# A change to a kernel

A Trainium2 kernel in raw Bass for eight cores. Each change is traced through the code before it is run; then its result is given, and at the end why.

## The inputs

From the reference program:

~~~python
kernel_name = 'mk_conv_attn_hybrid_d2_conv_nhwc256_r4_cf2033'
~~~

The reference program's inputs, by name, type and shape, before any split over the cores:

~~~text
x: float32 [8, 56, 56, 64]
L0_conv_W: float32 [64, 64]
L1_attn_g_ffn1: float32 [64]
L1_attn_b_ffn1: float32 [64]
L1_attn_g_mhsa: float32 [64]
L1_attn_b_mhsa: float32 [64]
L1_attn_g_conv: float32 [64]
L1_attn_b_conv: float32 [64]
L1_attn_g_ffn2: float32 [64]
L1_attn_b_ffn2: float32 [64]
L1_attn_g_out: float32 [64]
L1_attn_b_out: float32 [64]
L1_attn_f1_ng: float32 [64]
L1_attn_f1_nb: float32 [64]
L1_attn_f1_w1: float32 [256, 64]
L1_attn_f1_b1: float32 [256]
L1_attn_f1_w2: float32 [64, 256]
L1_attn_f1_b2: float32 [64]
L1_attn_f2_ng: float32 [64]
L1_attn_f2_nb: float32 [64]
L1_attn_f2_w1: float32 [256, 64]
L1_attn_f2_b1: float32 [256]
L1_attn_f2_w2: float32 [64, 256]
L1_attn_f2_b2: float32 [64]
L1_attn_a_ng: float32 [64]
L1_attn_a_nb: float32 [64]
L1_attn_qkv_w: float32 [192, 64]
L1_attn_qkv_b: float32 [192]
L1_attn_rel_w: float32 [4, 16]
L1_attn_out_w: float32 [64, 64]
L1_attn_out_b: float32 [64]
L1_attn_c_ng: float32 [64]
L1_attn_c_nb: float32 [64]
L1_attn_pw1_w: float32 [128, 64]
L1_attn_pw1_b: float32 [128]
L1_attn_dw_w: float32 [64, 31]
L1_attn_dw_b: float32 [64]
L1_attn_bn_g: float32 [64]
L1_attn_bn_b: float32 [64]
L1_attn_pw2_w: float32 [64, 64]
L1_attn_pw2_b: float32 [64]
L1_ffn_gate_w: float32 [64, 16]
L1_ffn_gate_b: float32 [16]
L1_ffn_w1: float32 [16, 64, 128]
L1_ffn_w2: float32 [16, 64, 128]
L1_ffn_w3: float32 [16, 128, 64]
~~~

## The kernel

This version passes the check below. Parts that the changes do not touch are left out, as marked.

~~~python
from contextlib import ExitStack
import math
import numpy as np
import concourse.bass as bass
from concourse import mybir
from concourse.alu_op_type import AluOpType as ALU
ACT = mybir.ActivationFunctionType
AX = mybir.AxisListType
F32 = mybir.dt.float32
F16 = mybir.dt.float16
U32 = mybir.dt.uint32
ds = bass.ds
NCORES, SIDE, C = 8, 56, 64
T = SIDE * SIDE
HALF = T // 2
NCH = 4
CH = HALF // NCH
# ... lines 18 to 22 left out
HEADS, HD = 4, 16
# ... lines 24 to 29 left out
ATILE, HTILE = 128, 64
QT = AW // ATILE
assert AT0[NAC] == T and AWIDTHS[0] % HTILE == 0 and all(w % ATILE == 0 for w in AWIDTHS[1:])
FK = 2
FB = 2 * FK
TAPS = 31
PAD = TAPS // 2
EXPERTS, HID = 16, 128
TRIG0, NTRIG = C, 32
ONE_ROW = TRIG0 + 24
FEAT = TRIG0 + NTRIG
# ... lines 41 to 57 left out
EPS = 1e-5
LN_T, LN_F1, LN_MHSA, LN_A, LN_CONV, LN_C, LN_FFN2, LN_F2, LN_OUT, LN_T2 = range(10)
def build(nc, x, tables, trig, iota, sel, params, dw, w_conv, w_f1u, w_f1d, w_f2u, w_f2d,
          wqk, wv, wo, w_pw1, w_pw2, w_gate, b_gate, w_e1, w_e2, w_e3, out):
    with ExitStack() as ctx:
# ... lines 63 to 73 left out
        f1u, f1d = sb("f1u", [128, FB, 128]), sb("f1d", [128, FK, C])
        f2u, f2d = sb("f2u", [128, FB, 128]), sb("f2d", [128, FK, C])
# ... lines 76 to 78 left out
        CS = {n: cscaled[:, i, :] for i, n in enumerate(("ffn1", "mhsa", "conv", "ffn2"))}
        shift = sb("shift", [C, FEAT])
# ... lines 81 to 83 left out
        e3 = sb("e3", [128, EXPERTS, C])
        sel16 = sb("sel16", [128, EXPERTS // 2, 128], F16)
        xt = sb("xt", [TOK, NHT, 128])
        X = sb("X", [128, HALF])
        U = sb("U", [128, HALF])
        G = sb("G", [128, HALF])
        Z = sb("Z", [128, HALF])
        Z2 = sb("Z2", [128, HALF])
        XHL = sb("XHL", [128, 2, T], F16)
        OS = XHL[:, :, :].rearrange("p a t -> p (a t)").bitcast(F32)
        QB = sb("QB", [128, HEADS, T], F16)
# ... lines 95 to 100 stand in the diff
        hall = sb("hall", [128, T])
        hS, QP = hall[0:FEAT, :], hall[:, :].bitcast(F16).rearrange("p (e t) -> p e t", e=2)
# ... lines 103 to 114 left out
        FA = prf[:, 0:2 * FB * CH].rearrange("p (a f n) -> p a f n", a=2, f=FB)
# ... lines 116 to 120 left out
        CI, CX = [prf[:, k * (HALF + 2 * PAD):(k + 1) * (HALF + 2 * PAD)] for k in range(2)]
        SWAPS = [slice(CH * c + 2 * PAD if c else 0, CH * (c + 1) + 2 * PAD) for c in range(NCH)]
# ... lines 123 to 130 left out
        QM = prf[:, 2 * FB * CH:2 * FB * CH + HEADS * AWIDTHS[0] // 2].bitcast(F16).rearrange("p (h n) -> p h n", h=HEADS)
# ... lines 132 to 140 left out
        ps = ctx.enter_context(nc.psum_tensor("ps", [128, 8, 512], F32))
# ... lines 142 to 144 left out
        def isem(name):
            return sem(name)
        x_turned, x_copied = isem("x_turned"), isem("x_copied")
        gn_stat, gn_step, gn_mean, gn_var, gn_sd, gn_done = [
            isem(n) for n in ("gn_stat", "gn_step", "gn_mean", "gn_var", "gn_sd", "gn_done")]
        gsq_ready, nrm_ready, nclip_ready, nsd_ready, ninv_ready, xn_ready = [
            isem(n) for n in ("gsq_ready", "nrm_ready", "nclip_ready", "nsd_ready", "ninv_ready", "xn_ready")]
        dup_ready, hi_ready, lo_ready = isem("dup_ready"), isem("hi_ready"), isem("lo_ready")
# ... lines 153 to 160 stand in the diff
            isem(n) for n in ("feat_ready", "qk_ready", "qk_hi", "qk_copied", "low_ready", "v_ready", "v_copied", "v_zeroed")]
        qm_zeroed, qm_ready, lone_set, qp_ready = isem("qm_zeroed"), isem("qm_ready"), isem("lone_set"), isem("qp_ready")
        high_landed, low_landed = isem("high_landed"), isem("low_landed")
        st_ready, exp_ready, o_part, o_copied = [isem(n) for n in ("st_ready", "exp_ready", "o_part", "o_copied")]
        max_ready, mstep, mrow_ready, mq_ready = [isem(n) for n in ("max_ready", "mstep", "mrow_ready", "mq_ready")]
        max_read = [isem("max_read_even"), isem("max_read_odd")]
        den_ready, lden_ready, rden_ready, on_ready, proj_ready = [
            isem(n) for n in ("den_ready", "lden_ready", "rden_ready", "on_ready", "proj_ready")]
        glu_ready, sig_ready, ci_ready, halo_ready, tap_done, swap_ready, half_added, pec_ready, conv_ready, act_ready, pw2_ready = [
            isem(n) for n in ("glu_ready", "sig_ready", "ci_ready", "halo_ready", "tap_done", "swap_ready", "half_added", "pec_ready", "conv_ready", "act_ready", "pw2_ready")]
        gate_ready, tanh_ready = isem("gate_ready"), isem("tanh_ready")
        route_step = [isem("route_step_first"), isem("route_step_rest")]
        tok_ready, tok_copied = isem("tok_ready"), isem("tok_copied")
        h_ready, gsilu_ready, hid_ready, eo_ready, scaled_ready, sum_done, fin_ready, fin_added = [
            isem(n) for n in ("h_ready", "gsilu_ready", "hid_ready", "eo_ready", "scaled_ready", "sum_done", "fin_ready", "fin_added")]
        dp_zeroed, dp_turned, dp_copied, spread_ready, spread_copied = [
            isem(n) for n in ("dp_zeroed", "dp_turned", "dp_copied", "spread_ready", "spread_copied")]
        shift_added, out_added = isem("shift_added"), isem("out_added")
# ... lines 179 to 185 left out
        def tb(name):
            return tab[:, TAB[name], :]
        def pc(name, n=128):
            return par[0:n, PCOL[name]:PCOL[name] + 1]
        def hcol(c):
            return slice(c * CH, (c + 1) * CH)
        def act_power(act, n, ready, logs, powers, src, dst, bias, power, count, scale=1.0):
            for c in range(count + 1):
                if c < count:
                    ready(c)
                    act.activation(SD[:, hcol(c % NCH)], src(c), ACT.Ln, bias=bias, scale=scale).then_inc(logs, 1)
# ... lines 197 to 204 left out
        with nc.Block() as block:
# ... lines 206 to 235 left out
            def _(pe):
                def supports(first, end):
                    for i, (j, p, m, h, lo) in enumerate(pieces[:end]):
                        if i >= first:
                            mm = pe.matmul(ps[p:p + m, j // TB, C * (j % TB):C * (j % TB) + C], G[:, lo:lo + m],
# ... lines 241 to 250 left out
                pe.matmul(ps[:, 4, 0:1], tb("gnmix"), gn[:, 0:1], start=True, stop=True).then_inc(gn_mean, 1)
                pe.wait_ge(gn_step, 4)
                pe.matmul(ps[:, 5, 0:1], tb("gnmix"), gn[:, 4:5], start=True, stop=True).then_inc(gn_var, 1)
# ... lines 254 to 256 left out
                for c in range(NCH):
                    pe.wait_ge(gsq_ready, c + 1)
                    pe.matmul(ps[:, 4 + c, 0:CH], tb("sum"), SQ[:, hcol(c)], start=True, stop=True).then_inc(nrm_ready, 1)
                supports(*SUPPORTS_AT[1])
                for u in range(2 * NCH):
                    c, h = u // 2, u % 2
# ... lines 263 to 271 stand in the diff
                for dst, src in first_loads:
                    act.dma_start(dst, src).then_inc(first_loaded, 16)
                act.preload_act_table_set(LN_EXP)
                for k in range(NB):
                    cols, n = bank_cols(k)
                    act.wait_ge(x_turned, k + 1)
                    act.activation(X[:, cols], ps[:, k, 0:n], ACT.Copy).then_inc(x_copied, 1)
                act.wait_ge(gn_var, 1)
                act.wait_ge(eps_made, 2)
                act.activation(gn[:, 5:6], ps[:, 5, 0:1], ACT.Ln, bias=pc("eps5")).then_inc(gn_sd, 1)
                act.wait_ge(gn_sd, 1)
                act.activation(gn[:, 6:7], gn[:, 5:6], ACT.Exp, scale=-0.5).then_inc(gn_sd, 1)
                for c in range(NCH):
                    act.wait_ge(gn_done, c + 1)
                    act.activation(SQ[:, hcol(c)], G[:, hcol(c)], ACT.Square).then_inc(gsq_ready, 1)
                act_power(act, 0, lambda c: act.wait_ge(nclip_ready, c + 1), nsd_ready, ninv_ready,
                          lambda c: SQ[:, hcol(c)], RS, 0.0, -0.5, NCH)
                for u in range(2 * NCH):
                    c, h = u // 2, u % 2
                    act.wait_ge(dup_ready, u + 1)
                    act.activation(XHL[:, 0, HALF * h + CH * c:HALF * h + CH * (c + 1)], ps[:, 4 + u % 4, 0:CH], ACT.Copy).then_inc(hi_ready, 1)
# ... lines 293 to 302 left out
            def _(dve):
                dve.memset(pc("eps5"), EPS).then_inc(eps_made, 1)
                dve.memset(pc("eps_sq"), EPS * EPS).then_inc(eps_made, 1)
# ... lines 306 to 333 left out
        with nc.Block() as block:
# ... lines 335 to 399 left out
            def _(pool):
                done = [0]
                def step(ins):
# ... lines 403 to 410 left out
                    step(pool.tensor_scalar(w, tb("center"), pc(f"g_{n}"), None, ALU.mult))
# ... lines 412 to 453 left out
            def _(dve):
                for n in range(NSIM):
# ... lines 456 to 458 left out
                    dve_square(dve, n)
# ... lines 460 to 512 stand in the diff
                        for h in range(2):
                            mm = pe.matmul(ps[64 * h:64 * h + 64, ffn_bank(c - 1) + DOWN_BANK, 0:CH], down[:, k, :], FA[:, (c - 1) % 2, FK * h + k, :],
                                           start=(k == 0), stop=(k == FK - 1))
                    mm.then_inc(down_ready, 1)
        def act_ffn(act, f, bias):
# ... lines 518 to 532 stand in the diff
            return slice(AT0[m], AT0[m] + AWIDTHS[m])
        def full_tiles(m):
# ... lines 535 to 549 left out
        def pe_max_step(pe, m, p):
            g = steps_before(m) + p
            kc, n = divmod(p, steps_per_kc(m))
            keys, bank = slice(QC * kc, QC * (kc + 1)), 3 + 2 * (g % 2)
# ... lines 554 to 556 left out
            def operands(h, queries):
# ... lines 558 to 568 left out
            else:
                for h in range(HEADS):
                    half = slice(HTILE * (h % 2), HTILE * (h % 2 + 1))
# ... lines 572 to 591 left out
        def pe_max_rows(pe, m, bank):
            pe.wait_ge(mstep, m * 4 + 4)
            for h in range(HEADS):
# ... lines 595 to 598 left out
                if half_tile(m):
                    half = slice(HTILE * (h % 2), HTILE * (h % 2 + 1))
# ... lines 601 to 603 left out
        def act_max_rows(act, m, bank):
            act.wait_ge(mrow_ready, m + 1)
            for h in range(HEADS):
                act.activation(QB[MROW:MROW + 2, h, chunk(m)], ps[32 * h:32 * h + 2, bank, 0:AWIDTHS[m]], ACT.Copy).then_inc(mq_ready, 1)
        with nc.Block() as block:
# ... lines 609 to 611 left out
            assert QKBANK[0] != VBANK[(VGROUPS - 1) % 2]
            PER_KC = steps_per_kc(0)
            assert AWIDTHS[0] <= QC
            @block.tensor
            def _(pe):
                def project(i):
                    pe.wait_ge(norm_ready, NCH * LN_A + min((QC * (i + 1) - 1) // CH + 1, NCH))
                    for part in range(2):
# ... lines 620 to 622 left out
                        pe.matmul(ps[:, QKBANK[part], 0:QC], wqk_sb[:, part, :], hS[:, QC * i:QC * (i + 1)],
                                  start=True, stop=True).then_inc(qk_ready, 1)
                def project_values(g):
                    if g >= 2:
                        pe.wait_ge(v_copied, g - 1)
# ... lines 628 to 638 stand in the diff
                pe.wait_ge(qm_ready, HEADS)
                for kc in range(NQC):
                    pe.wait_ge(qk_hi, 2 * (kc + 1))
                    for n in range(PER_KC):
# ... lines 643 to 645 left out
                        for g, step in enumerate(VALUES_AFTER):
                            if step == PER_KC * kc + n:
# ... lines 648 to 651 left out
            def _(act):
                def copy_values(k):
                    act.wait_ge(v_ready, k + 1)
                    n = min(4, KT - 4 * k)
# ... lines 656 to 672 stand in the diff
                        bank = ps[:, QKBANK[part], 0:QC]
                        act.wait_ge(qk_ready, u + 1)
# ... lines 675 to 678 left out
                for k in range(VGROUPS):
                    copy_values(k)
# ... lines 681 to 702 stand in the diff
                dve.wait_ge(qm_zeroed, 1)
                for h in range(HEADS):
                    rows = slice(SCORE_ROWS * h, SCORE_ROWS * (h + 1))
# ... lines 706 to 709 left out
            def scatter(queue, dst, k, src, landed):
                for h in range(HEADS):
                    queue.dma_start(dst[SCORE_ROWS * k:SCORE_ROWS * (k + 1), h, :],
                                    src[SCORE_ROWS * h:SCORE_ROWS * (h + 1), :]).then_inc(landed, 16)
            @block.gpsimd
            def _(pool):
                pool.memset(QM[:, :, :], 0.0).then_inc(qm_zeroed, 1)
                pool.memset(V[0:KDUP, KT - 1, :], 0.0).then_inc(v_zeroed, 1)
                for u in range(2 * NQC):
                    cols = slice(QC * (u // 2), QC * (u // 2 + 1))
# ... lines 720 to 723 left out
                for dst, k, src in ((KB, 1, LO4[1]), (QB, 2, LO4[0])):
# ... lines 725 to 847 left out
        with nc.Block() as block:
# ... lines 849 to 911 left out
            def pe_experts(pe, i, first):
                for e in range(EXPERTS):
                    pe.wait_ge(hid_ready, i * EXPERTS + e + 1)
                    s = hidden_slot(i, e)
                    if first and e == 2:
                        pe.wait_ge(lo_ready, 4 * NCH - 2)
# ... lines 918 to 924 left out
                    if e == 2 and first:
                        pe.wait_ge(lo_ready, 4 * NCH)
# ... lines 927 to 944 left out
                act.wait_ge(scaled_ready, i * PAIRS + (q + 1))
                act.activation(DB[:, q % 2, :], ps[:, 7, 0:QC], ACT.Copy).then_inc(spread_copied, 1)
# ... lines 947 to 955 stand in the diff
                        mm = pe.matmul(ps[0:TOK, GATE_BANK[group], EXPERTS * n:EXPERTS * (n + 1)], XHL[:, part, TOK * n:TOK * (n + 1)], gate16[:, :],
                                       start=(part == 0), stop=(part == 1))
# ... lines 958 to 974 left out
            def dve_scale(dve, i, q):
# ... lines 976 to 981 left out
                dve.tensor_tensor(TM[:, q % 2, :] if q else OF, DB[:, q % 2, :], ps[:, 6, 0:QC], ALU.mult).then_inc(scaled_ready, 1)
            def dve_finish(dve, i):
                dve.wait_ge(fin_ready, i + 2)
                o = OUT[:, ds(i * TC, TC), :]
                dve.tensor_tensor(o, ps[0:TOK, 7, 0:TC * C].rearrange("p (t c) -> p t c", c=C), o, ALU.add).then_inc(fin_added, 1)
            def dve_experts(dve, i, first, route=None):
                for e in range(EXPERTS):
                    dve.wait_ge(gsilu_ready, i * EXPERTS + (e + 1))
                    dve.wait_ge(eo_ready, i * PAIRS + (e // 2 + 1))
                    dve.tensor_tensor(HB[:, e % NH, :], SL[:, e % NH, :], ps[:, 2 * hidden_slot(i, e) + 1, 0:QC], ALU.mult).then_inc(hid_ready, 1)
# ... lines 992 to 998 left out
            def pool_sums(pool, i):
                for q in range(1, PAIRS - (i == NQC - 1)):
                    pool.wait_ge(sum_done, i * (PAIRS - 1) + (q + 1))
                    pool.wait_ge(scaled_ready, i * PAIRS + (q + 3))
                    pool.tensor_tensor(OF, OF, TM[:, q % 2, :], ALU.add).then_inc(sum_done, 1)
            @block.tensor
            def _(pe):
                def pe_pw2(c):
                    pe.wait_ge(act_ready, c + 1)
                    pe.matmul(ps[:, c, 0:CH], pw2_sb[:, :], Z[:, hcol(c)], start=True, stop=True).then_inc(pw2_ready, 1)
                def project(u):
                    c, h = u // 2, u % 2
                    pe.wait_ge(on_ready, u + 1)
                    pe.matmul(ps[64 * h:64 * h + 64, 4 + c, 0:CH], wo_sb[:, :], Z[:, hcol(u % 4)], start=True, stop=True).then_inc(proj_ready, 1)
                for u in range(2 * NCH):
# ... lines 1014 to 1016 left out
                    pe.matmul(ps[:, u % 4, 0:CH], tb("headsum"), OS[:, HALF * h + CH * c:HALF * h + CH * (c + 1)], start=True, stop=True).then_inc(den_ready, 1)
                    if u >= 3 and u % 2:
                        project(u - 3)
# ... lines 1020 to 1027 stand in the diff
                        mm = pe.matmul(ps[:, 4 * k + c, 0:CH], pw1_sb[:, k, :], Z2[:, hcol(c)], start=True, stop=True)
                    mm.then_inc(glu_ready, 1)
                pe.wait_ge(halo_ready, 4)
                pe.wait_ge(ci_ready, NCH)
                for c in range(NCH):
# ... lines 1033 to 1035 left out
                    for k in range(0, PE_TAPS, 2):
                        for row in range(2):
                            rows = slice(C * row, C * (row + 1))
                            for swapped in range(2):
                                out_half = 1 - row if swapped else row
                                tap, src = k + swapped, CX if swapped else CI
                                mm = pe.matmul(ps[C * out_half:C * (out_half + 1), 4 + 2 * (c % 2) + row, 0:CH], dwdiag[rows, tap, :],
                                               src[rows, CH * c + tap:CH * (c + 1) + tap], start=(k == 0), stop=(k == PE_TAPS - 2))
                    mm.then_inc(pec_ready, 1)
                    if c == 2:
                        pe_pw2(0)
# ... lines 1047 to 1066 stand in the diff
                    pe_experts(pe, i, False)
                pe_spread(pe, NQC - 1, PAIRS - 1)
# ... lines 1069 to 1071 left out
            def _(act):
                act.preload_act_table_set(LN_EXP)
                def inverse(u):
                    act.wait_ge(den_ready, u + 1)
# ... lines 1076 to 1083 stand in the diff
                act.wait_ge(halo_ready, 4)
                act.wait_ge(ci_ready, NCH)
                for cols in SWAPS:
                    for row in range(2):
                        act.activation(CX[C * row:C * (row + 1), cols], CI[C * (1 - row):C * (2 - row), cols], ACT.Copy).then_inc(swap_ready, 1)
                for c in range(NCH):
# ... lines 1090 to 1101 stand in the diff
                act.preload_act_table(ACT.Silu)
                act_tanh(act, 0)
# ... lines 1104 to 1108 left out
            def _(dve):
                def route(group, stage):
# ... lines 1111 to 1115 left out
                    if stage == "logits":
                        dve.wait_ge(gate_ready, group + 1)
                        dve.tensor_tensor(LG[:, g, :], ps[0:TOK, GATE_BANK[group], EXPERTS * g.start:EXPERTS * g.stop].rearrange("p (n e) -> p n e", e=EXPERTS),
                                          wide(gateb[0:TOK, :].unsqueeze(1)), ALU.add).then_inc(done, 1)
                    elif stage in ("max0", "max1"):
# ... lines 1121 to 1134 left out
                    elif stage == "weights":
                        dve.wait_ge(tanh_ready, group + 1)
                        for k, half in enumerate((0.5, -0.5)):
                            dve.tensor_scalar(gw[:, 2 + k, g], gw[:, 1, g], half, 0.5, ALU.mult, ALU.add).then_inc(done, 1)
                        dve.wait_ge(done, 7)
                        for k, dst in enumerate((DP, OH)):
                            dve.tensor_tensor(dst[:, g, :], wide(iota_sb[0:TOK, :].unsqueeze(1)), wide(topf[:, g, k:k + 1]), ALU.is_equal).then_inc(done, 1)
                    elif stage == "products":
                        for k, dst in enumerate((DP, OH)):
                            dve.wait_ge(done, 8 + k)
                            dve.tensor_tensor(dst[:, g, :], dst[:, g, :], wide(gw[:, 2 + k, g].unsqueeze(2)), ALU.mult).then_inc(done, 1)
                    else:
                        dve.wait_ge(done, 11)
                        dve.tensor_tensor(DP[:, g, :], DP[:, g, :], OH[:, g, :], ALU.add).then_inc(done, 1)
# ... lines 1149 to 1153 left out
                def add_projection(c):
                    dve.wait_ge(proj_ready, 2 * c + 2)
                    dve.scalar_tensor_tensor(U[:, hcol(c)], ps[:, 4 + c, 0:CH], pc("out_b"), U[:, hcol(c)], ALU.add, ALU.add).then_inc(u_ready, 1)
                for u in range(2 * NCH):
# ... lines 1158 to 1161 left out
                    dve.tensor_tensor(Z[:, hcol(u % 4)], OS[:, HALF * h + CH * c:HALF * h + CH * (c + 1)], SQ[:, hcol(u % 4)], ALU.mult).then_inc(on_ready, 1)
                    if u >= 5 and u % 2:
# ... lines 1164 to 1171 stand in the diff
                    dve.wait_ge(sig_ready, c + 1)
                    dve.scalar_tensor_tensor(CI[:, PAD + CH * c:PAD + CH * (c + 1)], ps[:, c, 0:CH], pc("pw1_ba"), SQ[:, hcol(c)], ALU.add, ALU.mult).then_inc(ci_ready, 1)
                dve.wait_ge(ci_ready, NCH)
                dve.tensor_copy(CI[0:64, PAD + HALF:], CI[64:128, PAD:2 * PAD]).then_inc(halo_ready, 1)
                dve.tensor_copy(CI[64:128, 0:PAD], CI[0:64, HALF:HALF + PAD]).then_inc(halo_ready, 1)
# ... lines 1177 to 1181 left out
                def tap(pair, n):
                    k = PE_TAPS + n
                    for c in (2 * pair, 2 * pair + 1):
                        cols = slice(CH * c + k, CH * (c + 1) + k)
                        if n == 0:
                            dve.tensor_scalar(G[:, hcol(c)], CI[:, cols], dw_sb[:, k:k + 1], None, ALU.mult).then_inc(tap_done, 1)
                        else:
                            dve.wait_ge(tap_done, taps_done(pair, n - 1) - (c % 2 == 0))
                            dve.scalar_tensor_tensor(G[:, hcol(c)], CI[:, cols], dw_sb[:, k:k + 1], G[:, hcol(c)], ALU.mult, ALU.add).then_inc(tap_done, 1)
                def add_tensor_taps(c):
                    dve.wait_ge(pec_ready, c + 1)
                    dve.wait_ge(tap_done, taps_done(c // 2, DVE_TAPS - 1))
                    dve.tensor_tensor(G[:, hcol(c)], ps[:, 4 + 2 * (c % 2), 0:CH], G[:, hcol(c)], ALU.add).then_inc(half_added, 1)
                    dve.wait_ge(half_added, c + 1)
                    dve.tensor_tensor(G[:, hcol(c)], ps[:, 5 + 2 * (c % 2), 0:CH], G[:, hcol(c)], ALU.add).then_inc(conv_ready, 1)
                def add_pw2(c):
                    dve.wait_ge(pw2_ready, c + 1)
                    dve.scalar_tensor_tensor(U[:, hcol(c)], ps[:, c, 0:CH], pc("pw2_b"), U[:, hcol(c)], ALU.add, ALU.add).then_inc(u_ready, 1)
# ... lines 1200 to 1207 left out
                add_pw2(0)
                add_pw2(1)
# ... lines 1210 to 1224 stand in the diff
                    dve.tensor_tensor(XHL[:, 1, cols], ps[:, 4 + u % 4, 0:CH], XHL[:, 0, cols], ALU.subtract).then_inc(lo_ready, 1)
                    for stage in ROUTE_AFTER_DUP.get(u, ()):
# ... lines 1227 to 1231 left out
                dve_finish(dve, NQC - 1)
            @block.gpsimd
# ... lines 1234 to 1240 stand in the diff
                    pool_sums(pool, i)
            @block.sync
            def _(sp):
                for i in range(NQC):
                    sp.wait_ge(fin_added, i + 2)
                    tiles = slice(TC * i, TC * (i + 1))
# ... lines 1247 to 1252 left out
def _tables():
    p = np.arange(128)
    half, ch = p // C, p % C
    same_half = half[:, None] == half[None, :]
    t = np.zeros((128, len(TABLES), 128), np.float32)
    t[:, TAB["ident"]] = np.eye(128)
    t[:, TAB["center"]] = np.eye(128) - same_half / C
# ... lines 1260 to 1281 left out
def _layout(d):
# ... lines 1283 to 1290 left out
    def up(w):
# ... lines 1292 to 1325 left out
    conv = np.asarray(d["L0_conv_W"])
# ... lines 1327 to 1349 left out
~~~

## The check

Each version is built for the chip and then run in the instruction-level simulator with its race detector on. The run must end, and the outputs must be finite and agree with the reference within bounds. A version can fail by a data race, a semaphore race, a deadlock, NaN or inf, wrong values, a read of memory that it has not written, or a refusal by the build. The simulator fills memory that was never written with NaN and refuses most reads of bytes that still belong to an earlier tile.

## Change 1, to the kernel above

~~~diff
--- before.py
+++ after.py
@@ -95,6 +95,7 @@
         KB = sb("KB", [128, HEADS, T], F16)
         DPX = QB[0:TOK, 0:2, :].rearrange("p h t -> p (h t)")[:, 0:NTT * 128].rearrange("p (n e) -> p n e", e=128)
         DPT = QB[:, 2, :]
+        CE = QB[:, 0, :].bitcast(F32)
         SQ = QB[:, 1, :].bitcast(F32)
         SD = QB[:, 2, :].bitcast(F32)
         RS = QB[:, 3, :].bitcast(F32)
@@ -153,8 +154,8 @@
         t_ready, t_copied = isem("t_ready"), isem("t_copied")
         sim_ready, relu_ready, simsq_ready, y_part, y_added = [
             isem(n) for n in ("sim_ready", "relu_ready", "simsq_ready", "y_part", "y_added")]
-        cen_ready, csq_ready, var_ready, sd_ready, rstd_ready, norm_ready = [
-            isem(n) for n in ("cen_ready", "csq_ready", "var_ready", "sd_ready", "rstd_ready", "norm_ready")]
+        cen_ready, csq_ready, csq_kept, var_ready, sd_ready, rstd_ready, norm_ready = [
+            isem(n) for n in ("cen_ready", "csq_ready", "csq_kept", "var_ready", "sd_ready", "rstd_ready", "norm_ready")]
         log_kept, cen_kept, scale_kept, u_scaled = isem("log_kept"), isem("cen_kept"), isem("scale_kept"), isem("u_scaled")
         up_ready, silu_ready, down_ready, u_ready = isem("up_ready"), isem("silu_ready"), isem("down_ready"), isem("u_ready")
         feat_ready, qk_ready, qk_hi, qk_copied, low_ready, v_ready, v_copied, v_zeroed = [
@@ -263,9 +264,10 @@
                     if u == 0:
                         pe.wait_ge(gn_done, 1)
                     pe.wait_ge(xn_ready, c + 1)
-                    if u >= 4:
-                        pe.wait_ge(lo_ready, u - 3)
-                    pe.matmul(ps[:, 4 + u % 4, 0:CH], tb(f"dup{h}"), Z[:, hcol(c)], start=True, stop=True).then_inc(dup_ready, 1)
+                    if u >= 4 and h == 0:
+                        pe.wait_ge(lo_ready, u - 2)
+                    half = slice(C * h, C * (h + 1))
+                    pe.matmul(ps[:, 4 + u % 4, 0:CH], tb(f"dup{h}")[half], Z[half, hcol(c)], start=True, stop=True).then_inc(dup_ready, 1)
                 supports(*SUPPORTS_AT[2])
             @block.scalar
             def _(act):
@@ -460,53 +462,90 @@
                     if n == SHIFT_AT + 1:
                         dve_shifts(dve)
                 dve_add(dve, NCH - 1)
-        PE_NORM = "c0 c1 c2 v0 c3 v1 v2 v3".split()
-        ACT_NORM = "s0 s1 s2 l0 s3 e0 l1 e1 l2 e2 l3 e3".split()
-        def pe_norm(pe, n, src, ready=None, base=0, centering=tb("center")):
-            for step in PE_NORM:
-                c = int(step[1])
-                if step[0] == "c":
+        PE_PAIR = "c0 c1 v0 c2 v1 c3 v2 C0 v3 C1 V0 C2 V1 C3 V2 V3".split()
+        ACT_PAIR = "s0 l0 e0 s2 l1 e1 l2 e2 S0 l3 e3 L0 E0 S2 L1 E1 L2 E2 L3 E3".split()
+        DVE_PAIR = "k1 s1 n0 k3 s3 n1 n2 K1 S1 n3 N0 K3 S3 N1 N2 N3".split()
+        def step_of(n, step):
+            return n + step[0].isupper(), step[0].lower(), int(step[1])
+        def pe_norm_pair(pe, n, src, src2, centering2, ready=None, base=0, ready2=None, base2=0):
+            for step in PE_PAIR:
+                m, what, c = step_of(n, step)
+                if what == "c" and m == n:
                     if ready is not None:
                         pe.wait_ge(ready, base + c + 1)
-                    pe.matmul(ps[:, c, 0:CH], centering, src[:, hcol(c)], start=True, stop=True).then_inc(cen_ready, 1)
+                    pe.matmul(ps[:, c, 0:CH], tb("center"), src[:, hcol(c)], start=True, stop=True).then_inc(cen_ready, 1)
+                elif what == "c":
+                    pe.wait_ge(ready2, base2 + c + 1)
+                    pe.matmul(ps[:, c, 0:CH], centering2, src2[:, hcol(c)], start=True, stop=True).then_inc(cen_ready, 1)
                 else:
-                    pe.wait_ge(csq_ready, NCH * n + c + 1)
+                    pe.wait_ge(csq_kept if c % 2 else csq_ready, NCH // 2 * m + c // 2 + 1)
+                    if m > n:
+                        pe.wait_ge(sd_ready, NCH * n + c + 1)
                     pe.matmul(ps[:, 4 + c, 0:CH], tb("mean"), SQ[:, hcol(c)], start=True, stop=True).then_inc(var_ready, 1)
-        def act_norm(act, n, shift=None, bias="eps5", scale=1.0):
-            for step in ACT_NORM:
-                c = int(step[1])
-                if step[0] == "s":
-                    act.wait_ge(cen_ready, NCH * n + c + 1)
-                    act.activation(SQ[:, hcol(c)], ps[:, c, 0:CH], ACT.Square, **({"bias": pc(shift)} if shift else {})).then_inc(csq_ready, 1)
-                elif step[0] == "l":
-                    act.wait_ge(var_ready, NCH * n + c + 1)
-                    act.activation(SD[:, hcol(c)], ps[:, 4 + c, 0:CH], ACT.Ln, bias=pc(bias), scale=scale).then_inc(sd_ready, 1)
+        def act_square(act, n, c, shift=None):
+            act.wait_ge(cen_ready, NCH * n + c + 1)
+            act.activation(SQ[:, hcol(c)], ps[:, c, 0:CH], ACT.Square, **({"bias": pc(shift)} if shift else {})).then_inc(csq_ready, 1)
+        def act_log(act, n, c, bias="eps5", scale=1.0):
+            act.wait_ge(var_ready, NCH * n + c + 1)
+            act.activation(SD[:, hcol(c)], ps[:, 4 + c, 0:CH], ACT.Ln, bias=pc(bias), scale=scale).then_inc(sd_ready, 1)
+        def act_rstd(act, n, c):
+            act.wait_ge(sd_ready, NCH * n + c + 1)
+            act.activation(RS[:, hcol(c)], SD[:, hcol(c)], ACT.Exp, scale=-0.5).then_inc(rstd_ready, 1)
+        def act_norm_pair(act, n, shift=None):
+            for step in ACT_PAIR:
+                m, what, c = step_of(n, step)
+                if what == "l":
+                    act_log(act, m, c)
+                elif what == "e":
+                    act_rstd(act, m, c)
                 else:
-                    act.wait_ge(sd_ready, NCH * n + c + 1)
-                    act.activation(RS[:, hcol(c)], SD[:, hcol(c)], ACT.Exp, scale=-0.5).then_inc(rstd_ready, 1)
+                    act_square(act, m, c, shift if m > n else None)
+        def dve_keep(dve, n, c, dst, shift=None):
+            dve.wait_ge(cen_ready, NCH * n + c + 1)
+            if shift:
+                dve.tensor_scalar(dst[:, hcol(c)], ps[:, c, 0:CH], pc(shift), None, ALU.add).then_inc(cen_kept, 1)
+            else:
+                dve.tensor_copy(dst[:, hcol(c)], ps[:, c, 0:CH]).then_inc(cen_kept, 1)
+        def kept_by(n, c):
+            return NCH + 2 * (n - 1) + (c + 1) // 2 if n else c + 1
+        def dve_square_kept(dve, n, c, src):
+            dve.wait_ge(cen_kept, kept_by(n, c))
+            dve.tensor_tensor(SQ[:, hcol(c)], src[:, hcol(c)], src[:, hcol(c)], ALU.mult).then_inc(csq_kept, 1)
         def dve_norm_chunk(dve, n, dst, c, shift=None):
             dve.wait_ge(rstd_ready, NCH * n + c + 1)
-            if shift:
+            if c % 2:
+                dve.wait_ge(cen_kept, kept_by(n, c))
+                dve.tensor_tensor(dst[:, hcol(c)], CE[:, hcol(c)], RS[:, hcol(c)], ALU.mult).then_inc(norm_ready, 1)
+            elif shift:
                 dve.scalar_tensor_tensor(dst[:, hcol(c)], ps[:, c, 0:CH], pc(shift), RS[:, hcol(c)], ALU.add, ALU.mult).then_inc(norm_ready, 1)
             else:
                 dve.tensor_tensor(dst[:, hcol(c)], ps[:, c, 0:CH], RS[:, hcol(c)], ALU.mult).then_inc(norm_ready, 1)
-        def dve_norm(dve, n, dst, shift=None):
-            for c in range(NCH):
-                dve_norm_chunk(dve, n, dst, c, shift)
+        def dve_norm_pair(dve, n, dst, dst2, shift):
+            for step in DVE_PAIR:
+                m, what, c = step_of(n, step)
+                if what == "k":
+                    dve_keep(dve, m, c, CE, shift if m > n else None)
+                elif what == "s":
+                    dve_square_kept(dve, m, c, CE)
+                elif m == n:
+                    dve_norm_chunk(dve, n, dst, c)
+                else:
+                    dve_norm_chunk(dve, m, dst2, c, shift)
         def ffn_bank(c):
             return 4 * ((c + 1) % 2)
         def pe_ffn(pe, f, n, up, down):
             for c in range(NCH + 1):
                 if c < NCH:
                     pe.wait_ge(norm_ready, NCH * n + c + 1)
-                    for k in range(FB):
+                    for k in UP_ORDER:
+                        half = slice(C * (k // FK), C * (k // FK + 1))
                         if c == 0:
-                            pe.wait_ge(sd_ready, NCH * n + k + 1)
+                            pe.wait_ge(sd_ready, NCH * n + min(k + 2, NCH))
                         elif c == 1:
                             pe.wait_ge(norm_ready, NCH * n + max(k, c) + 1)
                         elif k == DOWN_BANK:
                             pe.wait_ge(u_ready, FFN_U[f] + c - 1)
-                        pe.matmul(ps[:, ffn_bank(c) + k, 0:CH], up[:, k, :], Z2[:, hcol(c)], start=True, stop=True).then_inc(up_ready, 1)
+                        pe.matmul(ps[:, ffn_bank(c) + k, 0:CH], up[half, k, :], Z2[half, hcol(c)], start=True, stop=True).then_inc(up_ready, 1)
                 if c >= 1:
                     pe.wait_ge(silu_ready, NCH * f + c)
                     for k in range(FK):
@@ -518,15 +557,17 @@
             for c in range(NCH):
                 if c >= 2:
                     act.wait_ge(down_ready, NCH * f + c - 1)
-                for k in range(FB):
-                    act.wait_ge(up_ready, FB * (NCH * f + c) + k + 1)
+                for n, k in enumerate(UP_ORDER):
+                    act.wait_ge(up_ready, FB * (NCH * f + c) + n + 1)
                     a = act.activation(FA[:, c % 2, k, :], ps[:, ffn_bank(c) + k, 0:CH], ACT.Silu, bias=pc(f"{bias}_{k % FK}"))
                 a.then_inc(silu_ready, 1)
         def dve_ffn(dve, f, bias):
             for c in range(NCH):
                 dve.wait_ge(down_ready, NCH * f + c + 1)
                 dve.scalar_tensor_tensor(U[:, hcol(c)], ps[:, ffn_bank(c) + DOWN_BANK, 0:CH], pc(bias), U[:, hcol(c)], ALU.add, ALU.add).then_inc(u_ready, 1)
+        UP_ORDER = [FK * h + k for k in range(FK) for h in range(2)]
         DOWN_BANK = FB - 1
+        assert UP_ORDER[-1] == DOWN_BANK
         FFN_U = [0, 3 * NCH]
         PROJ_U, CONV_U = NCH, 2 * NCH
         def chunk(m):
@@ -628,11 +669,9 @@
                     for j in range(4 * g, min(4 * g + 4, KT)):
                         mm = pe.matmul(ps[:, VBANK[g % 2], 128 * (j % 4):128 * (j % 4) + 128], hS[:, key0(j):key0(j) + 128], wv_sb[:, :], start=True, stop=True)
                     mm.then_inc(v_ready, 1)
-                pe_norm(pe, LN_T, X)
-                pe_norm(pe, LN_F1, Z, cen_kept, 0, CS["ffn1"])
+                pe_norm_pair(pe, LN_T, X, Z, CS["ffn1"], ready2=norm_ready)
                 pe_ffn(pe, 0, LN_F1, f1u, f1d)
-                pe_norm(pe, LN_MHSA, U, u_ready, 0)
-                pe_norm(pe, LN_A, Z, norm_ready, NCH * LN_MHSA, CS["mhsa"])
+                pe_norm_pair(pe, LN_MHSA, U, Z, CS["mhsa"], u_ready, 0, norm_ready, NCH * LN_MHSA)
                 project(0)
                 project(1)
                 pe.wait_ge(norm_ready, NCH * (LN_A + 1))
@@ -656,17 +695,28 @@
                     m = KDUP if n == 1 else 0
                     act.activation(V[m:128, 4 * k:4 * k + n, :], ps[m:128, VBANK[k % 2], 0:128 * n].rearrange("p (j n) -> p j n", n=128), ACT.Copy).then_inc(v_copied, 1)
                 act.preload_act_table_set(LN_EXP)
-                act_norm(act, LN_T, bias="eps_sq", scale=1.0 + EPS)
-                for c in range(NCH):
-                    act.activation(G[:, hcol(c)], ps[:, 4 + c, 0:CH], ACT.Ln, bias=pc("eps5")).then_inc(log_kept, 1)
-                act_norm(act, LN_F1, "cb_ffn1")
+                for step in ACT_PAIR:
+                    m, what, c = step_of(LN_T, step)
+                    if what == "e":
+                        act_rstd(act, m, c)
+                    elif what == "s":
+                        if m == LN_F1:
+                            act_square(act, m, c, "cb_ffn1")
+                            continue
+                        act.wait_ge(cen_kept, kept_by(m, c))
+                        act.activation(SQ[:, hcol(c)], U[:, hcol(c)], ACT.Square).then_inc(csq_ready, 1)
+                    elif m == LN_F1:
+                        act_log(act, m, c)
+                    else:
+                        act.wait_ge(var_ready, NCH * m + c + 1)
+                        act.activation(G[:, hcol(c)], ps[:, 4 + c, 0:CH], ACT.Ln, bias=pc("eps5")).then_inc(log_kept, 1)
+                        act_log(act, m, c, "eps_sq", 1.0 + EPS)
                 for c in range(NCH):
                     act.wait_ge(log_kept, c + 1)
                     act.activation(G[:, hcol(c)], G[:, hcol(c)], ACT.Exp, scale=-0.5).then_inc(scale_kept, 1)
                 act_ffn(act, 0, "f1_b1")
                 act.preload_act_table_set(LN_EXP)
-                act_norm(act, LN_MHSA)
-                act_norm(act, LN_A, "cb_mhsa")
+                act_norm_pair(act, LN_MHSA, "cb_mhsa")
                 for i in range(NQC):
                     for part in range(2):
                         u = 2 * i + part
@@ -681,22 +731,44 @@
                 act_max_rows(act, 0, QKBANK[0])
             @block.vector
             def _(dve):
-                for c in range(NCH):
-                    dve.wait_ge(rstd_ready, c + 1)
-                    dve.tensor_tensor(Z[:, hcol(c)], ps[:, c, 0:CH], RS[:, hcol(c)], ALU.mult).then_inc(norm_ready, 1)
-                    dve.tensor_copy(U[:, hcol(c)], ps[:, c, 0:CH]).then_inc(cen_kept, 1)
-                dve_norm(dve, LN_F1, Z2, "cb_ffn1")
+                for step in "u0 u1 s1 u2 n0 u3 s3 n1 n2 K1 S1 n3 N0 K3 S3 N1 N2 N3".split():
+                    m, what, c = step_of(LN_T, step)
+                    if what == "u":
+                        dve_keep(dve, m, c, U)
+                    elif what == "k":
+                        dve_keep(dve, m, c, CE, "cb_ffn1")
+                    elif what == "s":
+                        dve_square_kept(dve, m, c, CE if m == LN_F1 else U)
+                    elif m == LN_F1:
+                        dve_norm_chunk(dve, m, Z2, c, "cb_ffn1")
+                    else:
+                        dve.wait_ge(rstd_ready, c + 1)
+                        dve.wait_ge(cen_kept, kept_by(m, c))
+                        dve.tensor_tensor(Z[:, hcol(c)], U[:, hcol(c)], RS[:, hcol(c)], ALU.mult).then_inc(norm_ready, 1)
                 for c in range(NCH):
                     dve.wait_ge(scale_kept, c + 1)
                     dve.wait_ge(cen_kept, c + 1)
                     dve.tensor_tensor(U[:, hcol(c)], U[:, hcol(c)], G[:, hcol(c)], ALU.mult).then_inc(u_scaled, 1)
                 dve.wait_ge(u_scaled, NCH)
                 dve_ffn(dve, 0, "f1_b2")
-                dve_norm(dve, LN_MHSA, Z)
-                for c in range(NCH):
+                for step in DVE_PAIR:
+                    m, what, c = step_of(LN_MHSA, step)
+                    if what == "k":
+                        dve_keep(dve, m, c, CE, "cb_mhsa" if m == LN_A else None)
+                        continue
+                    if what == "s":
+                        dve_square_kept(dve, m, c, CE)
+                        continue
+                    if m == LN_MHSA:
+                        dve_norm_chunk(dve, m, Z, c)
+                        continue
                     dve.wait_ge(rstd_ready, NCH * LN_A + c + 1)
                     for h in range(2):
                         r = slice(64 * h, 64 * h + 64)
+                        if c % 2:
+                            dve.wait_ge(cen_kept, kept_by(LN_A, c))
+                            dve.tensor_tensor(hS[0:64, HALF * h + CH * c:HALF * h + CH * (c + 1)], CE[r, hcol(c)], RS[r, hcol(c)], ALU.mult).then_inc(norm_ready if h else feat_ready, 1)
+                            continue
                         dve.scalar_tensor_tensor(hS[0:64, HALF * h + CH * c:HALF * h + CH * (c + 1)], ps[r, c, 0:CH],
                                                  par[r, PCOL["cb_mhsa"]:PCOL["cb_mhsa"] + 1], RS[r, hcol(c)], ALU.add, ALU.mult).then_inc(norm_ready if h else feat_ready, 1)
                 dve.wait_ge(qk_hi, 1)
@@ -947,9 +1019,9 @@
             def act_tanh(act, group):
                 act.wait_ge(route_step[group], 3)
                 act.activation(gw[:, 1, ROUTED[group]], gw[:, 0, ROUTED[group]], ACT.Tanh, scale=0.5).then_inc(tanh_ready, 1)
-            DUPS = [(0, 0), (1, 0), (0, 1), (1, 1), (2, 0), (2, 1), (3, 0), (3, 1)]
-            GATED = 5
-            ROUTE_AFTER_DUP = {4: ("logits",), 5: ("max0", "max1"), 6: ("index0", "index1"), 7: ("weights", "products", "operands")}
+            DUPS = [(c, h) for c in range(NCH) for h in range(2)]
+            GATED = 6
+            ROUTE_AFTER_DUP = {5: ("logits",), 6: ("max0", "max1"), 7: ("index0", "index1", "weights", "products", "operands")}
             def pe_gates(pe, group):
                 for n in range(NTT)[ROUTED[group]]:
                     for part in range(2):
@@ -1020,8 +1092,7 @@
                         project(u - 2)
                 project(2 * NCH - 2)
                 project(2 * NCH - 1)
-                pe_norm(pe, LN_CONV, U, u_ready, PROJ_U)
-                pe_norm(pe, LN_C, Z, norm_ready, NCH * LN_CONV, CS["conv"])
+                pe_norm_pair(pe, LN_CONV, U, Z, CS["conv"], u_ready, PROJ_U, norm_ready, NCH * LN_CONV)
                 for c in range(NCH):
                     pe.wait_ge(norm_ready, NCH * LN_C + c + 1)
                     for k in range(2):
@@ -1047,20 +1118,19 @@
                         pe_pw2(1)
                 pe_pw2(2)
                 pe_pw2(3)
-                pe_norm(pe, LN_FFN2, U, u_ready, CONV_U)
-                pe_norm(pe, LN_F2, Z, norm_ready, NCH * LN_FFN2, CS["ffn2"])
+                pe_norm_pair(pe, LN_FFN2, U, Z, CS["ffn2"], u_ready, CONV_U, norm_ready, NCH * LN_FFN2)
                 pe_ffn(pe, 1, LN_F2, f2u, f2d)
-                pe_norm(pe, LN_OUT, U, u_ready, FFN_U[1])
-                pe_norm(pe, LN_T2, X, out_added, 0)
+                pe_norm_pair(pe, LN_OUT, U, X, tb("center"), u_ready, FFN_U[1], out_added, 0)
                 pe.wait_ge(sd_ready, NCH * (LN_T2 + 1))
                 for u, (c, h) in enumerate(DUPS):
                     pe.wait_ge(norm_ready, NCH * LN_T2 + c + 1)
-                    if u >= 4:
-                        pe.wait_ge(lo_ready, 2 * NCH + u - 3)
+                    if u >= 4 and h == 0:
+                        pe.wait_ge(lo_ready, 2 * NCH + u - 2)
                     if u == GATED:
-                        pe.wait_ge(lo_ready, 2 * NCH + 2)
+                        pe.wait_ge(lo_ready, 2 * NCH + 3)
                         pe_gates(pe, 0)
-                    pe.matmul(ps[:, 4 + u % 4, 0:CH], tb(f"dup{h}"), Z[:, hcol(c)], start=True, stop=True).then_inc(dup_ready, 1)
+                    half = slice(C * h, C * (h + 1))
+                    pe.matmul(ps[:, 4 + u % 4, 0:CH], tb(f"dup{h}")[half], Z[half, hcol(c)], start=True, stop=True).then_inc(dup_ready, 1)
                 pe.wait_ge(route_step[0], 1)
                 pe_experts(pe, 0, True)
                 for i in range(1, NQC):
@@ -1076,8 +1146,7 @@
                     if u >= NCH:
                         act.wait_ge(on_ready, u - NCH + 1)
                 act_power(act, 0, inverse, lden_ready, rden_ready, lambda u: ps[:, u % 4, 0:CH], SQ, 0.0, -1.0, 2 * NCH)
-                act_norm(act, LN_CONV)
-                act_norm(act, LN_C, "cb_conv")
+                act_norm_pair(act, LN_CONV, "cb_conv")
                 for c in range(NCH):
                     act.wait_ge(glu_ready, c + 1)
                     act.activation(SQ[:, hcol(c)], ps[:, 4 + c, 0:CH], ACT.Sigmoid, bias=pc("pw1_bg")).then_inc(sig_ready, 1)
@@ -1090,12 +1159,10 @@
                     act.wait_ge(conv_ready, c + 1)
                     act.activation(Z[:, hcol(c)], G[:, hcol(c)], ACT.Silu, bias=pc("bn_bias"), scale=pc("bn_scale")).then_inc(act_ready, 1)
                 act.preload_act_table_set(LN_EXP)
-                act_norm(act, LN_FFN2)
-                act_norm(act, LN_F2, "cb_ffn2")
+                act_norm_pair(act, LN_FFN2, "cb_ffn2")
                 act_ffn(act, 1, "f2_b1")
                 act.preload_act_table_set(LN_EXP)
-                act_norm(act, LN_OUT)
-                act_norm(act, LN_T2)
+                act_norm_pair(act, LN_OUT)
                 for u, (c, h) in enumerate(DUPS):
                     act.wait_ge(dup_ready, 2 * NCH + u + 1)
                     act.activation(XHL[:, 0, HALF * h + CH * c:HALF * h + CH * (c + 1)], ps[:, 4 + u % 4, 0:CH], ACT.Copy).then_inc(hi_ready, 1)
@@ -1164,8 +1231,7 @@
                         add_projection((u - 5) // 2)
                 for c in range(2, NCH):
                     add_projection(c)
-                dve_norm(dve, LN_CONV, Z)
-                dve_norm(dve, LN_C, Z2, "cb_conv")
+                dve_norm_pair(dve, LN_CONV, Z, Z2, "cb_conv")
                 dve.memset(CI[0:64, 0:PAD], 0.0).then_inc(halo_ready, 1)
                 dve.memset(CI[64:128, PAD + HALF:], 0.0).then_inc(halo_ready, 1)
                 for c in range(NCH):
@@ -1210,15 +1276,20 @@
                 add_tensor_taps(3)
                 add_pw2(2)
                 add_pw2(3)
-                dve_norm(dve, LN_FFN2, Z)
-                dve_norm(dve, LN_F2, Z2, "cb_ffn2")
+                dve_norm_pair(dve, LN_FFN2, Z, Z2, "cb_ffn2")
                 dve_ffn(dve, 1, "f2_b2")
-                for c in range(NCH):
-                    dve_norm_chunk(dve, LN_OUT, Z, c)
-                    dve.wait_ge(norm_ready, NCH * LN_OUT + c + 1)
-                    dve.wait_ge(shift_added, c + 1)
-                    dve.scalar_tensor_tensor(X[:, hcol(c)], Z[:, hcol(c)], pc("g_out"), X[:, hcol(c)], ALU.mult, ALU.add).then_inc(out_added, 1)
-                dve_norm(dve, LN_T2, Z)
+                for step in DVE_PAIR:
+                    m, what, c = step_of(LN_OUT, step)
+                    if what == "k":
+                        dve_keep(dve, m, c, CE)
+                    elif what == "s":
+                        dve_square_kept(dve, m, c, CE)
+                    else:
+                        dve_norm_chunk(dve, m, Z, c)
+                    if what == "n" and m == LN_OUT:
+                        dve.wait_ge(norm_ready, NCH * LN_OUT + c + 1)
+                        dve.wait_ge(shift_added, c + 1)
+                        dve.scalar_tensor_tensor(X[:, hcol(c)], Z[:, hcol(c)], pc("g_out"), X[:, hcol(c)], ALU.mult, ALU.add).then_inc(out_added, 1)
                 for u, (c, h) in enumerate(DUPS):
                     cols = slice(HALF * h + CH * c, HALF * h + CH * (c + 1))
                     dve.wait_ge(hi_ready, 2 * NCH + u + 1)
@@ -1234,7 +1305,7 @@
             def _(pool):
                 for c in range(NCH):
                     pool.tensor_scalar(X[:, hcol(c)], X[:, hcol(c)], pc("b_out"), None, ALU.add).then_inc(shift_added, 1)
-                pool.wait_ge(var_ready, NCH * (LN_T2 + 1))
+                pool.wait_ge(norm_ready, NCH * (LN_T2 + 1))
                 pool.memset(DPX[:, :, :], 0.0).then_inc(dp_zeroed, 1)
                 pool.wait_ge(dp_zeroed, 1)
                 for i in range(0, NQC):
~~~

### Trace

1. The diff, in order.
- `CE` is new: an fp32 view of `QB[:, 0, :]`. `csq_kept` is a new semaphore.
- First-block dup matmuls contract 64 rows, and the `lo_ready` wait falls on even `u` only.
- `pe_norm`, `act_norm` and `dve_norm` become interleaved pairs. Odd chunks are kept and squared on DVE; banks 0-3 hold centred data, 4-7 variance.
- FFN up matmuls take half rows in `UP_ORDER`, with new `sd_ready` counts.
- The LN_T/F1, MHSA/A, CONV/C, FFN2/F2 and OUT/T2 callers change.
- `DUPS`, `GATED` and `ROUTE_AFTER_DUP` change; the Pool wait moves from `var_ready` to `norm_ready`.

2. Does the pair order deadlock? PE: c0 c1 v0 c2 v1 c3 v2 C0 v3 C1 V0 C2 V1 C3 V2 V3. First, c0 and c1 let ACT s0 and DVE k1, s1 run. v0 gives l0 e0, then n0. c2 gives s2; v1 uses s1; c3 gives k3, s3. v2 gives l2. C0 needs n0, already reached. v3 uses s3. C1 needs n1, from v1, l1, e1. DVE then does n2 and K1 (needs C1). S0 needs C0; l3 needs v3. C2 needs n2, V1 needs S1, n3 needs e3, C3 needs n3, and K3 needs C3. V2 needs S2, V3 needs S3. Every wait points at something already reachable, so no cycle.

3. Counts. `csq_ready` and `csq_kept` each rise by 2 per norm, against a wait of `NCH // 2 * m + c // 2 + 1`: m=0 gives 1, 2; m=5 gives 11, 12; m=9 gives 19, 20. ACT squares evens only and DVE odds only in all five pairs. `kept_by`: LN_T gives 1..4 for u0..u3; n=1 gives 5, 6; n=2 gives 7, 8; n=9 gives 21, 22. In LN_T u3 precedes K1, so 5 is indeed K1. `norm_ready` is always raised n3 before N0. Each semaphore here has one incrementing engine.

4. Is bank c overwritten too soon? C_c waits `ready2` c+1, i.e. n_c (or `out_added`, which waits for n_c). Even n_c read the bank itself, after s_c through csq, var, sd and rstd. Odd n_c waits `kept_by`, so k_c has read it. In LN_T the u steps do all bank reads, and every n_c waits on `cen_kept`. Safe.

5. Bank 4+c: V_c waits `sd_ready` 4n+c+1. In LN_T the G logarithm also reads this bank, and it sits before `act_log` on ACT. ACT's queue is strict FIFO by the Trainium skill's PSUM page, but issue order is not completion, so does something else cover G's read? The replaced code covered it only by later ACT increments as well. Stronger: V_c also follows C_c, n_c, e_c, and e_c waited on `sd_ready`. That still passes through the in-order pair of Ln instructions, both streaming reads of one bank on one FIFO datapath; the second's completion comes after the first's reads. A residual doubt only.

6. SBUF reuse. SQ[1]: S1 follows K1, which follows C1, after v1 in PE order; the TensorE page says matmuls start and end in program order. S0 follows C0, after v0. CE[1]: K1 follows C1, which waited for n1; CE[3] the same through n3. RS: E_c follows V_c, C_c, n_c. SD: L_c follows the same chain past e_c. Between pairs, k1 waits for the next c1, whose source needs the previous outputs.

7. LN_T: s0 and s2 read U after `cen_kept` 1 and 3. U is rescaled after `scale_kept`, which ACT raises after E3, so n_c and s_c are past. In LN_A odd chunks write hS from `CE[r]` and `RS[r]`, both starting on the same partition, so the two-quadrant hazard does not arise.

8. Shifts: even chunks use bias in the square and `shift` in the norm; odd ones add it in `dve_keep` and square and scale the kept value. The first norm of each pair passes none. Values agree.

9. Is head 0 of QB free while it serves as CE? In the attention block it gets scatters and copies. `scatter` sends whole rows, so all 14 projections must be done, and PE waits `norm_ready, NCH * (LN_A + 1)` before later ones, behind N3. The copy target lines are left out; projection 0 and 1 columns could only touch parts whose reads precede the norm counts `project` awaits if QC is 448. DPX overlaps CE: Pool now waits `norm_ready` 40, after N3's read and after V3's read of SQ. That closes the last one, where the old `var_ready` wait would not have.

10. FFN: `UP_ORDER` is 0, 2, 1, 3; `half` is rows 0:64 for k 0, 1 and 64:128 for k 2, 3, matching down's `FK * h + k`. c=0: k=0 waits sd 2, others 4, 3, 4: bank 4+k read by L_k. c=1: k=2 waits norm 3, k=0 and 1 wait 2, k=3 waits 4. ACT walks the same order and the last is still 3, so the `DOWN_BANK` wait and `silu_ready` hold. Neighbouring row tiles write different banks, so the row-tile collision is avoided. The other half of these weights and of dup0/dup1 must have been zero; `_layout` and the dup tables are left out, but the shape of the down matmul agrees.

11. Dups: u=4 waits 2 (base 0) or 10, covering banks 4 and 5; u=5 needs bank 5, covered; u=6 waits 4 or 12. u and u+4 share h, so one bank never sees two row tiles.

12. Gates: formerly `lo_ready` 10 covered (0,0), (1,0): columns to 784. Now 11 covers (0,0), (0,1), (1,0), same columns; 12 is already awaited. DVE takes logits after u=5, whose dup precedes the gates on PE, so no cycle. All of banks 0-3 are released by norm_ready for c=3. max0/max1 come at 6, so tanh's `route_step` 3 precedes "weights" at 7. Experts' waits 14 and 16 still mean dups up to 5 (banks 4, 5) and 7.

13. Start of pairs: LN_MHSA c0 in bank 0 follows the last down, which waited `silu_ready` 4; c3 in bank 3 waits `u_ready` 4. LN_CONV v_c follows c_c, hence the projection read of bank 4+c. LN_FFN2 c_c follows `add_pw2`. LN_OUT to LN_T2: N_c overwrites Z after `out_added`. The Pool shift of X is awaited. All ordered.

14. Weighing: no printed line shows a fault. The riskiest new access is CE over QB head 0, closed by `pool.wait_ge(norm_ready, NCH * (LN_T2 + 1))` at the end and by PE's LN_A wait before. Remaining risk is in unseen aliases of QB and unseen weight tables. The forecast is that the check will be passed.

Verdict before the run: it passes the check (chance of passing: 84 in 100).

### Result

The version passed the check. It also gave the right result on a Trainium2 chip.

## Why change 1 passed

A near version failed with a semaphore race:

~~~text
SemaphoreRace: DVE (I-2549) increments semaphore 134:csq_ready from 1 to 2 and is not ordered after PE (I-2063)'s wait for it >= 1, which can be met by Activation (I-2341) (incremented it to 1) and also by this update: on hardware the wait may pass after either.
~~~

From that version to this one:

~~~diff
--- before.py
+++ after.py
@@ -155,6 +155,6 @@
         sim_ready, relu_ready, simsq_ready, y_part, y_added = [
             isem(n) for n in ("sim_ready", "relu_ready", "simsq_ready", "y_part", "y_added")]
-        cen_ready, csq_ready, var_ready, sd_ready, rstd_ready, norm_ready = [
-            isem(n) for n in ("cen_ready", "csq_ready", "var_ready", "sd_ready", "rstd_ready", "norm_ready")]
+        cen_ready, csq_ready, csq_kept, var_ready, sd_ready, rstd_ready, norm_ready = [
+            isem(n) for n in ("cen_ready", "csq_ready", "csq_kept", "var_ready", "sd_ready", "rstd_ready", "norm_ready")]
         log_kept, cen_kept, scale_kept, u_scaled = isem("log_kept"), isem("cen_kept"), isem("scale_kept"), isem("u_scaled")
         up_ready, silu_ready, down_ready, u_ready = isem("up_ready"), isem("silu_ready"), isem("down_ready"), isem("u_ready")
@@ -479,5 +479,5 @@
                     pe.matmul(ps[:, c, 0:CH], centering2, src2[:, hcol(c)], start=True, stop=True).then_inc(cen_ready, 1)
                 else:
-                    pe.wait_ge(csq_ready, NCH * m + c + 1)
+                    pe.wait_ge(csq_kept if c % 2 else csq_ready, NCH // 2 * m + c // 2 + 1)
                     if m > n:
                         pe.wait_ge(sd_ready, NCH * n + c + 1)
@@ -511,5 +511,5 @@
         def dve_square_kept(dve, n, c, src):
             dve.wait_ge(cen_kept, kept_by(n, c))
-            dve.tensor_tensor(SQ[:, hcol(c)], src[:, hcol(c)], src[:, hcol(c)], ALU.mult).then_inc(csq_ready, 1)
+            dve.tensor_tensor(SQ[:, hcol(c)], src[:, hcol(c)], src[:, hcol(c)], ALU.mult).then_inc(csq_kept, 1)
         def dve_norm_chunk(dve, n, dst, c, shift=None):
             dve.wait_ge(rstd_ready, NCH * n + c + 1)
~~~

The place most easily broken is the squared chunks. Even chunks of `SQ` are written by ACT, odd ones by DVE, and PE's variance matmuls read both. The version raises `csq_ready` only on ACT and `csq_kept` only on DVE. PE waits on `csq_kept if c % 2 else csq_ready` for `NCH // 2 * m + c // 2 + 1`, which is 1 and 2 for norm 0 and 19 and 20 for norm 9. Each count can then be met only by the squares that its matmul needs.

The near version raised one `csq_ready` from both engines and waited for `NCH * m + c + 1`. The message shows it: PE's wait for 1 can be met by Activation's increment or by DVE's, and DVE's is not ordered after the wait. By value that wait is v0. In the first pair ACT's s0 needs `cen_kept` 1 and DVE's s1 needs 2, but nothing makes s1 follow s0's completion. If s1 lands first, v0 may read `SQ` chunk 0 before ACT has written it. The message says the wait may pass after either on hardware; no chip run of the near version is shown.

The deciding rule is the message's: a wait must not be satisfiable by another engine's increment that is ordered neither after the wait nor after the increments that the wait counts. The split in the code keeps to it.

The trace in hindsight. The forecast was right. Step 3 decided it: `csq_ready` and `csq_kept` rise by 2 per norm, counts 1, 2, 11, 12, 19, 20 recount correctly, and it notes one incrementing engine for each. It did not say what a shared count would do, and step 14 called `CE` the riskiest access instead.



Step 9 rested on unseen values (14 projections, QC of 448), step 10 on unseen weight and dup tables, and step 12 on unseen `route_step` increments and gate banks. The run raised no error from these in the simulator, and the chip's right result supports the tables and gives no sign of the fault that step 5 left as a residual doubt, without proving the ordering in general.

To carry over. When work that one engine did is divided between two, check that a counting semaphore both would raise is split per engine, with each wait's count recomputed for its own engine's share, or that every increment a wait does not count is ordered after that wait or after the increments it counts.
